# A change to a kernel

A Trainium2 kernel in Tile for eight cores. Each change is traced through the code before it is run; then its result is given, and at the end why.

## The inputs

From the reference program:

~~~python
kernel_name = 'mk_seq_preln_d1_jaxref_r8_98e748'
_drawn_inputs = setup_float32
def setup_float32(seed: int=0):
    np.random.seed(seed)
    _w = jnp.asarray
    def _L0_attn_setup():
        import jax, jax.numpy as jnp
        import numpy as np
        FEATS = 128
        HEAD = 16
        HEAD_DIM = FEATS // HEAD
        EPS = 1e-12
        def _l2norm(t):
            n = jnp.sqrt(jnp.sum(t * t, axis=-1, keepdims=True))
            return t / jnp.maximum(n, EPS)
        key = jax.random.key(0)
        ks = jax.random.split(key, 10)
        s = 0.02
        inp = {'x': jax.random.normal(ks[0], (4, 256, FEATS), dtype=jnp.float32), 'Wq': jax.random.normal(ks[1], (FEATS, FEATS), dtype=jnp.float32) * s, 'bq': jnp.zeros((FEATS,), dtype=jnp.float32), 'Wk': jax.random.normal(ks[2], (FEATS, FEATS), dtype=jnp.float32) * s, 'bk': jnp.zeros((FEATS,), dtype=jnp.float32), 'Wv': jax.random.normal(ks[3], (FEATS, FEATS), dtype=jnp.float32) * s, 'bv': jnp.zeros((FEATS,), dtype=jnp.float32), 'Wo': jax.random.normal(ks[4], (FEATS, FEATS), dtype=jnp.float32) * s, 'bo': jnp.zeros((FEATS,), dtype=jnp.float32), 'm': jnp.full((HEAD,), 0.5, dtype=jnp.float32)}
        return inp
    _L0_attn_in = _L0_attn_setup()
    def _L0_ffn_setup():
        import jax, jax.numpy as jnp
        import numpy as np
        B, S, H, E, K = (4, 256, 128, 8, 2)
        F = 4 * H
        key = jax.random.key(0)
        ks = jax.random.split(key, 6)
        s_h = 1.0 / np.sqrt(H)
        s_f = 1.0 / np.sqrt(F)
        return {'x': jax.random.normal(ks[0], (B, S, H), dtype=jnp.float32), 'Wg': jax.random.uniform(ks[1], (E, H), minval=-s_h, maxval=s_h, dtype=jnp.float32), 'w1': jax.random.uniform(ks[2], (E, H, F), minval=-s_h, maxval=s_h, dtype=jnp.float32), 'b1': jax.random.uniform(ks[3], (E, F), minval=-s_h, maxval=s_h, dtype=jnp.float32), 'w2': jax.random.uniform(ks[4], (E, F, H), minval=-s_f, maxval=s_f, dtype=jnp.float32), 'b2': jax.random.uniform(ks[5], (E, H), minval=-s_f, maxval=s_f, dtype=jnp.float32)}
    _L0_ffn_in = _L0_ffn_setup()
    _d = {'L0_attn_x': _L0_attn_in['x'], 'L0_attn_Wq': _L0_attn_in['Wq'], 'L0_attn_bq': _L0_attn_in['bq'], 'L0_attn_Wk': _L0_attn_in['Wk'], 'L0_attn_bk': _L0_attn_in['bk'], 'L0_attn_Wv': _L0_attn_in['Wv'], 'L0_attn_bv': _L0_attn_in['bv'], 'L0_attn_Wo': _L0_attn_in['Wo'], 'L0_attn_bo': _L0_attn_in['bo'], 'L0_attn_m': _L0_attn_in['m'], 'L0_ffn_Wg': _L0_ffn_in['Wg'], 'L0_ffn_w1': _L0_ffn_in['w1'], 'L0_ffn_b1': _L0_ffn_in['b1'], 'L0_ffn_w2': _L0_ffn_in['w2'], 'L0_ffn_b2': _L0_ffn_in['b2']}
    _x0 = _d['L0_attn_x']
    _d['L0_attn_x'] = jax.random.normal(jax.random.fold_in(jax.random.key(0), 1), (16, 256, 128), dtype=_x0.dtype)
    del _x0
    return _d
def setup_float32(seed=0):
    import zlib
    import numpy as np
    out = dict(_drawn_inputs(seed))
    spreads = {'L0_attn_bq': (0.0, 0.597),
     'L0_attn_bk': (0.0, 0.298),
     'L0_attn_bv': (0.0, 0.297),
     'L0_attn_bo': (0.0, 0.1),
     'L0_attn_m': (0.5, 0.6)}
    factors = {'L0_attn_Wk': 3.393, 'L0_attn_Wv': 3.557, 'L0_ffn_b1': 8.0, 'L0_ffn_b2': 6.768}
    for name, (base, spread) in spreads.items():
        noise = np.random.default_rng([zlib.crc32(name.encode()), seed]).standard_normal(out[name].shape)
        drawn = base * np.exp(spread * noise) if base else spread * noise
        out[name] = jnp.asarray(drawn.astype(out[name].dtype))
    for name, factor in factors.items():
        out[name] = (out[name] * factor).astype(out[name].dtype)
    return out
def setup_inputs():
    return {k: jnp.asarray(v).astype(jnp.bfloat16) for k, v in setup_float32(0).items()}
~~~

## The kernel

This version passes the check below.

~~~python
import math
import concourse.bass as bass
import concourse.tile as tile
from concourse import mybir
from concourse.kernels.custom_comms.mesh import tile_mesh_allgather_device
F32 = mybir.dt.float32
BF = mybir.dt.bfloat16
ALU = mybir.AluOpType
ACTF = mybir.ActivationFunctionType
AX = mybir.AxisListType
def input_shard_spec():
    return {"L0_attn_x": (("core_a", "core_b", "hbm"), None, None)}
def kernel(tc: tile.TileContext, ins: dict, outs: list) -> None:
    nc = tc.nc
    ins = {k: v[:] for k, v in ins.items()}
    out = outs[0][:]
    x = ins["L0_attn_x"]
    E, C, NT = 8, 4, 4
    ctx = []
    def pool(name, **kw):
        p = tc.tile_pool(name=name, **kw)
        ctx.append(p)
        return p.__enter__()
    cst = pool("cst", bufs=1)
    wk = pool("wk", bufs=1)
    gp = pool("gp", bufs=6)
    xt = cst.tile([128, 2, 2, 128], BF, name="xt")
    nc.sync.dma_start(out=xt[:], in_=x.rearrange("b (p j) f -> p b j f", j=2))
    wqkv = cst.tile([128, 3, 128], BF, name="wqkv")
    nc.scalar.dma_start(out=wqkv[:, 0, :], in_=ins["L0_attn_Wq"])
    nc.scalar.dma_start(out=wqkv[:, 1, :], in_=ins["L0_attn_Wk"])
    nc.scalar.dma_start(out=wqkv[:, 2, :], in_=ins["L0_attn_Wv"])
    wo = cst.tile([128, 128], BF, name="wo")
    brow = cst.tile([1, 4, 128], BF, name="brow")
    for i, n in enumerate(["bq", "bk", "bv", "bo"]):
        nc.sync.dma_start(out=brow[:, i, :], in_=ins["L0_attn_" + n].unsqueeze(0))
    mcol = cst.tile([16, 1], BF, name="mcol")
    nc.sync.dma_start(out=mcol[:], in_=ins["L0_attn_m"].unsqueeze(1))
    wg = cst.tile([8, 128], BF, name="wg")
    b1r = cst.tile([8, 512], BF, name="b1r")
    b2r = cst.tile([8, 128], BF, name="b2r")
    w1 = cst.tile([128, 8, 512], BF, name="w1")
    w2 = cst.tile([128, 8, 4, 128], BF, name="w2")
    nc.sync.dma_start(out=wo[:], in_=ins["L0_attn_Wo"])
    nc.sync.dma_start(out=wg[:], in_=ins["L0_ffn_Wg"])
    nc.sync.dma_start(out=b1r[:], in_=ins["L0_ffn_b1"])
    nc.sync.dma_start(out=b2r[:], in_=ins["L0_ffn_b2"])
    w1v = ins["L0_ffn_w1"].rearrange("e h f -> h e f")
    w2v = ins["L0_ffn_w2"].rearrange("e (p c) h -> p e c h", c=4)
    for g in range(4):
        nc.sync.dma_start(out=w1[:, 2 * g : 2 * g + 2, :], in_=w1v[:, 2 * g : 2 * g + 2, :])
        nc.sync.dma_start(out=w2[:, 2 * g : 2 * g + 2], in_=w2v[:, 2 * g : 2 * g + 2])
    ident = cst.tile([128, 128], BF, name="ident")
    nc.vector.memset(ident[:], 1.0)
    nc.gpsimd.affine_select(out=ident[:], in_=ident[:], pattern=[[1, 128]], compare_op=ALU.is_equal,
                            fill=0.0, base=0, channel_multiplier=-1)
    eh = cst.tile([16, 128], BF, name="eh")
    nc.vector.memset(eh[:], 1.0)
    nc.gpsimd.affine_select(out=eh[:], in_=eh[:], pattern=[[1, 128]], compare_op=ALU.is_ge,
                            fill=0.0, base=0, channel_multiplier=-8)
    nc.gpsimd.affine_select(out=eh[:], in_=eh[:], pattern=[[-1, 128]], compare_op=ALU.is_ge,
                            fill=0.0, base=7, channel_multiplier=8)
    ones = cst.tile([1, 512], BF, name="ones")
    nc.vector.memset(ones[:], 1.0)
    ps = pool("ps", bufs=1, space=bass.MemoryType.PSUM)
    th = wk.tile([16, 1], F32, name="th")
    cpw = wk.tile([16, 2], F32, name="cpw")
    nc.vector.memset(cpw[:, 0:1], 1.0 / math.e)
    nc.vector.memset(cpw[:, 1:2], 1.0 / 256.0)
    sh = wk.tile([16, 1], F32, name="sh")
    nc.gpsimd.tensor_tensor(th[:], cpw[:, 0:1], mcol[:], ALU.pow)
    nc.vector.tensor_scalar(th[:], th[:], 1.0, None, ALU.add)
    nc.vector.reciprocal(th[:], th[:])
    nc.gpsimd.tensor_tensor(sh[:], cpw[:, 1:2], th[:], ALU.pow)
    esc = wk.tile([16, 128], F32, name="esc")
    nc.vector.tensor_scalar(esc[:], eh[:], sh[:], None, ALU.mult)
    eh32 = wk.tile([16, 128], F32, name="eh32")
    nc.vector.tensor_copy(eh32[:], eh[:])
    p_m = ps.tile([128, 512], F32, name="p_m", tag="misc", bufs=2)
    nc.tensor.matmul(p_m[:, 0:128], esc[:], eh32[:], start=True, stop=True)
    nc.tensor.matmul(p_m[:, 128:256], eh[:], eh[:], start=True, stop=True)
    smask = wk.tile([128, 128], F32, name="smask")
    nc.vector.tensor_copy(smask[:], p_m[:, 0:128])
    bones = wk.tile([128, 128], BF, name="bones")
    nc.vector.tensor_copy(bones[:], p_m[:, 128:256])
    p_w = ps.tile([128, 5, 8], BF, name="p_w", tag="misc", bufs=2)
    nc.tensor.transpose(p_w[:, 4, :], wg[:], ident[:8, :8])
    b1v = b1r[:].rearrange("e (p c) -> e p c", c=4)
    for c in range(C):
        nc.tensor.transpose(p_w[:, c, :], b1v[:, :, c], ident[:8, :8])
    b1t = cst.tile([128, 5, 8], F32, name="b1t")
    nc.vector.tensor_copy(b1t[:], p_w[:])
    wgt = cst.tile([128, 8], BF, name="wgt")
    nc.vector.tensor_copy(wgt[:], p_w[:, 4, :])
    mhalf = cst.tile([128, 4], F32, name="mhalf")
    nc.vector.memset(mhalf[:], -0.5)
    def layernorm(src, dst, nm):
        st = wk.tile([128, 4, 6], F32, name="st" + nm)
        mv = wk.tile([128, 4, 2], F32, name="mv" + nm)
        rs = wk.tile([128, 4], F32, name="rs" + nm)
        for t in range(NT):
            nc.vector.bn_stats(out=st[:, t, :], in_=src[t])
            nc.vector.bn_aggr(out=mv[:, t, :], in_=st[:, t, :])
        nc.vector.tensor_scalar(rs[:], mv[:, :, 1], 1e-5, None, ALU.add)
        nc.gpsimd.tensor_tensor(rs[:], rs[:], mhalf[:], ALU.pow)
        for t in range(NT):
            nc.vector.tensor_scalar(dst[t], src[t], mv[:, t, 0:1], rs[:, t : t + 1], ALU.subtract, ALU.mult)
    xs = [xt[:, t // 2, t % 2, :] for t in range(NT)]
    xh = wk.tile([128, 4, 128], BF, name="xh")
    layernorm(xs, [xh[:, t, :] for t in range(NT)], "1")
    p_t = ps.tile([128, 512], BF, name="p_t", tag="misc", bufs=2)
    for t in range(NT):
        nc.tensor.transpose(p_t[:, t * 128 : (t + 1) * 128], xh[:, t, :], ident[:])
    xT = wk.tile([128, 512], BF, name="xT")
    nc.scalar.copy(xT[:], p_t[:])
    p_q = ps.tile([128, 512], F32, name="p_q", tag="eo", bufs=2)
    nc.tensor.matmul(p_q[:], wqkv[:, 0, :], xT[:], start=True, stop=False)
    nc.tensor.matmul(p_q[:], brow[:, 0, :], ones[:], start=False, stop=True)
    p_kv = [ps.tile([128, 2, 256], F32, name=f"p_kv{i}", tag="h", bufs=4) for i in range(2)]
    for t in range(NT):
        o = p_kv[t // 2][:, t % 2, :]
        nc.tensor.matmul(o, xT[:, t * 128 : (t + 1) * 128], wqkv[:, 1:3, :], start=True, stop=False)
        nc.tensor.matmul(o, ones[:, 0:128], brow[:, 1:3, :], start=False, stop=True)
    sqk = wk.tile([128, 4, 128], F32, name="sqk")
    ssk = wk.tile([128, 4, 16], F32, name="ssk")
    kh = wk.tile([128, 4, 128], BF, name="kh")
    vv = wk.tile([128, 4, 128], BF, name="vv")
    for i in range(2):
        nc.scalar.activation(sqk[:, 2 * i : 2 * i + 2, :], p_kv[i][:, :, 0:128], ACTF.Square)
        nc.scalar.copy(vv[:, 2 * i : 2 * i + 2, :], p_kv[i][:, :, 128:256])
        nc.vector.tensor_reduce(ssk[:, 2 * i : 2 * i + 2, :],
                                sqk[:, 2 * i : 2 * i + 2, :].rearrange("p t (h d) -> p t h d", d=8), AX.X, ALU.add)
        nc.scalar.activation(ssk[:, 2 * i : 2 * i + 2, :], ssk[:, 2 * i : 2 * i + 2, :], ACTF.Sqrt)
        nc.vector.reciprocal(ssk[:, 2 * i : 2 * i + 2, :], ssk[:, 2 * i : 2 * i + 2, :])
        for j in range(2):
            nc.vector.scalar_tensor_tensor(
                kh[:, 2 * i + j, :].rearrange("p (h d) -> p h d", d=8),
                ssk[:, 2 * i + j, :].unsqueeze(2).to_broadcast([128, 16, 8]), 1e12,
                p_kv[i][:, j, 0:128].rearrange("p (h d) -> p h d", d=8), ALU.min, ALU.mult)
    sqq = wk.tile([128, 512], BF, name="sqq")
    nc.scalar.activation(sqq[:], p_q[:], ACTF.Square)
    p_s = ps.tile([128, 512], F32, name="p_s", tag="misc", bufs=2)
    nc.tensor.matmul(p_s[:], bones[:], sqq[:], start=True, stop=True)
    rq = wk.tile([128, 512], F32, name="rq")
    nc.scalar.activation(rq[:], p_s[:], ACTF.Sqrt)
    qh = wk.tile([128, 512], BF, name="qh")
    nc.vector.reciprocal(rq[:], rq[:])
    nc.vector.scalar_tensor_tensor(qh[:], rq[:], 1e12, p_q[:], ALU.min, ALU.mult)
    p_vk = ps.tile([128, 2, 128], F32, name="p_vk", tag="misc", bufs=2)
    vkm = wk.tile([128, 2, 128], BF, name="vkm")
    mb = wk.tile([128, 2, 128], BF, name="mb")
    p_mb = ps.tile([128, 2, 128], F32, name="p_mb", tag="misc", bufs=2)
    for b in range(2):
        for j in range(2):
            nc.tensor.matmul(p_vk[:, b, :], vv[:, 2 * b + j, :], kh[:, 2 * b + j, :], start=(j == 0), stop=(j == 1))
    nc.vector.tensor_tensor(vkm[:], p_vk[:], smask[:].unsqueeze(1).to_broadcast([128, 2, 128]), ALU.mult)
    for b in range(2):
        nc.tensor.matmul(p_mb[:, b, :], vkm[:, b, :], wo[:], start=True, stop=True)
    nc.vector.tensor_copy(mb[:], p_mb[:])
    p_y = ps.tile([128, 4, 128], F32, name="p_y", tag="eo", bufs=2)
    for t in range(NT):
        nc.tensor.matmul(p_y[:, t, :], qh[:, t * 128 : (t + 1) * 128], mb[:, t // 2, :], start=True, stop=False)
        nc.tensor.matmul(p_y[:, t, :], ones[:, 0:128], brow[:, 3, :], start=False, stop=True)
    x1 = wk.tile([128, 4, 128], F32, name="x1")
    nc.vector.tensor_tensor(x1[:], p_y[:], xt[:].rearrange("p b j f -> p (b j) f"), ALU.add)
    xh2 = wk.tile([128, 4, 128], BF, name="xh2")
    layernorm([x1[:, t, :] for t in range(NT)], [xh2[:, t, :] for t in range(NT)], "2")
    p_t2 = ps.tile([128, 512], BF, name="p_t2", tag="misc", bufs=2)
    for t in range(NT):
        nc.tensor.transpose(p_t2[:, t * 128 : (t + 1) * 128], xh2[:, t, :], ident[:])
    xT2 = wk.tile([128, 512], BF, name="xT2")
    nc.vector.tensor_copy(xT2[:], p_t2[:])
    p_g = ps.tile([128, 4, 8], F32, name="p_g", tag="misc", bufs=2)
    for t in range(NT):
        nc.tensor.matmul(p_g[:, t, :], xT2[:, t * 128 : (t + 1) * 128], wgt[:], start=True, stop=True)
    lg = wk.tile([128, 4, 8], F32, name="lg")
    nc.vector.tensor_copy(lg[:], p_g[:])
    mx = wk.tile([128, 4, 8], F32, name="mx")
    for t in range(NT):
        nc.vector.max(out=mx[:, t, :], in_=lg[:, t, :])
    msk = wk.tile([128, 4, 8], F32, name="msk")
    nc.vector.tensor_tensor(msk[:], lg[:], mx[:, :, 1:2].to_broadcast([128, 4, 8]), ALU.is_ge)
    nc.vector.tensor_tensor(lg[:], lg[:], mx[:, :, 0:1].to_broadcast([128, 4, 8]), ALU.subtract)
    ce = wk.tile([128, 4, 8], F32, name="ce")
    nc.vector.memset(ce[:], math.e)
    nc.gpsimd.tensor_tensor(lg[:], ce[:], lg[:], ALU.pow)
    sm = wk.tile([128, 4], F32, name="sm")
    nc.vector.tensor_reduce(sm[:], lg[:], AX.X, ALU.add)
    nc.vector.reciprocal(sm[:], sm[:])
    nc.vector.tensor_tensor(lg[:], lg[:], msk[:], ALU.mult)
    gate = wk.tile([128, 4, 8], F32, name="gate")
    nc.vector.tensor_tensor(gate[:], lg[:], sm[:].unsqueeze(2).to_broadcast([128, 4, 8]), ALU.mult)
    gbf = wk.tile([128, 4, 8], BF, name="gbf")
    nc.vector.tensor_copy(gbf[:], gate[:])
    p_gt = ps.tile([8, 512], BF, name="p_gt", tag="misc", bufs=2)
    for t in range(NT):
        nc.tensor.transpose(p_gt[:, t * 128 : (t + 1) * 128], gbf[:, t, :], ident[:])
    gT = wk.tile([8, 512], BF, name="gT")
    nc.vector.tensor_copy(gT[:], p_gt[:])
    p_b2 = ps.tile([128, 4, 128], F32, name="p_b2", tag="misc", bufs=2)
    for t in range(NT):
        nc.tensor.matmul(p_b2[:, t, :], gT[:, t * 128 : (t + 1) * 128], b2r[:], start=True, stop=True)
    acc = wk.tile([128, 4, 128], F32, name="acc")
    nc.vector.tensor_tensor(acc[:], p_b2[:], x1[:], ALU.add)
    mine = wk.tile([128, 4, 128], BF, name="mine")
    w1x = w1[:].rearrange("h e (p c) -> h e c p", c=4)
    for e in range(E):
        p_e = ps.tile([128, 4, 128], F32, name="p_e", tag="eo", bufs=2)
        gs = []
        for c in range(C):
            p_h = ps.tile([128, 512], F32, name="p_h", tag="h", bufs=4)
            nc.tensor.matmul(p_h[:], w1x[:, e, c, :], xT2[:], start=True, stop=True)
            g = gp.tile([128, 512], BF, name="g")
            nc.scalar.activation(g[:], p_h[:], ACTF.Gelu, bias=b1t[:, c, e : e + 1])
            gs.append(g)
        for t in range(NT):
            for c in range(C):
                nc.tensor.matmul(p_e[:, t, :], gs[c][:, t * 128 : (t + 1) * 128], w2[:, e, c, :],
                                 start=(c == 0), stop=(c == C - 1))
        for t in range(NT):
            dst = mine if e == E - 1 else acc
            nc.vector.scalar_tensor_tensor(dst[:, t, :], p_e[:, t, :], gate[:, t, e : e + 1], acc[:, t, :],
                                           ALU.mult, ALU.add)
    every = cst.tile([128, 8, 512], BF, name="every")
    tile_mesh_allgather_device(tc, every[:], mine[:].rearrange("p t f -> p (t f)"), "R p f -> S p R f",
                               replica_groups=[list(range(8))])
    ov = out.rearrange("(r b) (p j) f -> p r b j f", r=8, j=2)
    ev = every[:].rearrange("p r (b j f) -> p r b j f", b=2, j=2)
    for r in range(8):
        nc.sync.dma_start(out=ov[:, r], in_=ev[:, r])
    for p in reversed(ctx):
        p.__exit__(None, None, None)
~~~

## The check

Each version is built for the chip and then run in the instruction-level simulator with its race detector on. The run must end, and the outputs must be finite and agree with the reference within bounds. A version can fail by a data race, a semaphore race, a deadlock, NaN or inf, wrong values, a read of memory that it has not written, or a refusal by the build. The simulator fills memory that was never written with NaN and refuses most reads of bytes that still belong to an earlier tile. Tile gives a tile its slot at its first write; tiles of one tag take their slots in the order in which the code first writes them, while other ready work may be reordered; a deadlock over slots is found when the kernel is built. The race detector takes semaphore waits and drains, with what follows from them, as order. Queue order serves between TensorE's matmuls and transposes, except in the row-tile case below; on another engine it does not order a compute instruction's write after an earlier compute instruction's read, whatever the distance. It also counts as data races, when nothing orders them, two engines on one PSUM bank and 32-partition quadrant, reads included; two matmuls from different row tiles of one tiling mode into one bank and quadrant; and two Pool instructions in which different Q7 cores both read or both write the same 16 partitions, the cores being counted from each operand's start partition. A wait on an engine's compute instruction covers its earlier compute instructions. Most reads of SBUF or PSUM bytes last written under another tensor's name are refused, padding included.

## Change 1, to the kernel above

~~~diff
--- before.py
+++ after.py
@@ -1,13 +1,13 @@
-import math
 import concourse.bass as bass
 import concourse.tile as tile
 from concourse import mybir
-from concourse.kernels.custom_comms.mesh import tile_mesh_allgather_device
+from concourse.libnrt import PhysicalAddress, get_dma_mask_from_physical, logical_to_physical_core_id
 F32 = mybir.dt.float32
 BF = mybir.dt.bfloat16
 ALU = mybir.AluOpType
 ACTF = mybir.ActivationFunctionType
 AX = mybir.AxisListType
+ENG = mybir.EngineType
 def input_shard_spec():
     return {"L0_attn_x": (("core_a", "core_b", "hbm"), None, None)}
 def kernel(tc: tile.TileContext, ins: dict, outs: list) -> None:
@@ -15,41 +15,53 @@
     ins = {k: v[:] for k, v in ins.items()}
     out = outs[0][:]
     x = ins["L0_attn_x"]
-    E, C, NT = 8, 4, 4
+    E, C = 8, 4
     ctx = []
     def pool(name, **kw):
         p = tc.tile_pool(name=name, **kw)
         ctx.append(p)
         return p.__enter__()
     cst = pool("cst", bufs=1)
-    wk = pool("wk", bufs=1)
-    gp = pool("gp", bufs=6)
+    wk = pool("wk", bufs=2)
+    gp = pool("gp", bufs=3)
+    ps = pool("ps", bufs=2, space=bass.MemoryType.PSUM)
+    every = cst.tile([128, 2, 8, 256], BF, name="every")
+    ov = out.rearrange("(r b) (p j) f -> b p r (j f)", r=8, j=2)
     xt = cst.tile([128, 2, 2, 128], BF, name="xt")
-    nc.sync.dma_start(out=xt[:], in_=x.rearrange("b (p j) f -> p b j f", j=2))
     wqkv = cst.tile([128, 3, 128], BF, name="wqkv")
-    nc.scalar.dma_start(out=wqkv[:, 0, :], in_=ins["L0_attn_Wq"])
-    nc.scalar.dma_start(out=wqkv[:, 1, :], in_=ins["L0_attn_Wk"])
-    nc.scalar.dma_start(out=wqkv[:, 2, :], in_=ins["L0_attn_Wv"])
     wo = cst.tile([128, 128], BF, name="wo")
     brow = cst.tile([1, 4, 128], BF, name="brow")
-    for i, n in enumerate(["bq", "bk", "bv", "bo"]):
-        nc.sync.dma_start(out=brow[:, i, :], in_=ins["L0_attn_" + n].unsqueeze(0))
     mcol = cst.tile([16, 1], BF, name="mcol")
-    nc.sync.dma_start(out=mcol[:], in_=ins["L0_attn_m"].unsqueeze(1))
     wg = cst.tile([8, 128], BF, name="wg")
-    b1r = cst.tile([8, 512], BF, name="b1r")
     b2r = cst.tile([8, 128], BF, name="b2r")
     w1 = cst.tile([128, 8, 512], BF, name="w1")
+    w1c = cst.tile([128, 8, 512], BF, name="w1c")
+    w1p = cst.tile([128, 8, 512], BF, name="w1p")
     w2 = cst.tile([128, 8, 4, 128], BF, name="w2")
-    nc.sync.dma_start(out=wo[:], in_=ins["L0_attn_Wo"])
-    nc.sync.dma_start(out=wg[:], in_=ins["L0_ffn_Wg"])
-    nc.sync.dma_start(out=b1r[:], in_=ins["L0_ffn_b1"])
-    nc.sync.dma_start(out=b2r[:], in_=ins["L0_ffn_b2"])
     w1v = ins["L0_ffn_w1"].rearrange("e h f -> h e f")
     w2v = ins["L0_ffn_w2"].rearrange("e (p c) h -> p e c h", c=4)
-    for g in range(4):
-        nc.sync.dma_start(out=w1[:, 2 * g : 2 * g + 2, :], in_=w1v[:, 2 * g : 2 * g + 2, :])
-        nc.sync.dma_start(out=w2[:, 2 * g : 2 * g + 2], in_=w2v[:, 2 * g : 2 * g + 2])
+    nc.sync.dma_start(out=xt[:], in_=x.rearrange("b (p j) f -> p b j f", j=2))
+    nc.sync.dma_start(out=wqkv[:, 1, :], in_=ins["L0_attn_Wk"])
+    nc.sync.dma_start(out=wqkv[:, 2, :], in_=ins["L0_attn_Wv"])
+    nc.sync.dma_start(out=wqkv[:, 0, :], in_=ins["L0_attn_Wq"])
+    nc.gpsimd.dma_start(out=mcol[:], in_=ins["L0_attn_m"].unsqueeze(1))
+    for i, n in enumerate(["bq", "bk", "bv", "bo"]):
+        nc.gpsimd.dma_start(out=brow[:, i, :], in_=ins["L0_attn_" + n].unsqueeze(0))
+    def load_w1(a, b):
+        nc.sync.dma_start(out=w1[:, a:b, :], in_=w1v[:, a:b, :])
+        nc.sync.dma_start(out=w1c[:, a:b, :], in_=w1v[127:128, a:b, :].to_broadcast([128, b - a, 512]))
+    load_w1(0, 2)
+    nc.sync.dma_start(out=wo[:], in_=ins["L0_attn_Wo"])
+    nc.sync.dma_start(out=w1p[127:128, :, :], in_=ins["L0_ffn_b1"].unsqueeze(0))
+    nc.sync.dma_start(out=wg[:], in_=ins["L0_ffn_Wg"])
+    nc.sync.dma_start(out=b2r[:], in_=ins["L0_ffn_b2"])
+    load_w1(2, 4)
+    nc.sync.dma_start(out=w2[:, 0:2], in_=w2v[:, 0:2])
+    load_w1(4, 6)
+    nc.sync.dma_start(out=w2[:, 2:4], in_=w2v[:, 2:4])
+    load_w1(6, 8)
+    nc.sync.dma_start(out=w2[:, 4:6], in_=w2v[:, 4:6])
+    nc.sync.dma_start(out=w2[:, 6:8], in_=w2v[:, 6:8])
     ident = cst.tile([128, 128], BF, name="ident")
     nc.vector.memset(ident[:], 1.0)
     nc.gpsimd.affine_select(out=ident[:], in_=ident[:], pattern=[[1, 128]], compare_op=ALU.is_equal,
@@ -60,173 +72,276 @@
                             fill=0.0, base=0, channel_multiplier=-8)
     nc.gpsimd.affine_select(out=eh[:], in_=eh[:], pattern=[[-1, 128]], compare_op=ALU.is_ge,
                             fill=0.0, base=7, channel_multiplier=8)
-    ones = cst.tile([1, 512], BF, name="ones")
+    ones = cst.tile([1, 256], BF, name="ones")
     nc.vector.memset(ones[:], 1.0)
-    ps = pool("ps", bufs=1, space=bass.MemoryType.PSUM)
-    th = wk.tile([16, 1], F32, name="th")
-    cpw = wk.tile([16, 2], F32, name="cpw")
-    nc.vector.memset(cpw[:, 0:1], 1.0 / math.e)
+    eps = cst.tile([128, 1], F32, name="eps")
+    nc.vector.memset(eps[:], 1e-5)
+    mhalf = cst.tile([128, 2], F32, name="mhalf")
+    nc.vector.memset(mhalf[:], -0.5)
+    cpw = cst.tile([16, 2], F32, name="cpw")
+    nc.vector.memset(cpw[:, 0:1], 0.36787944117144233)
     nc.vector.memset(cpw[:, 1:2], 1.0 / 256.0)
-    sh = wk.tile([16, 1], F32, name="sh")
-    nc.gpsimd.tensor_tensor(th[:], cpw[:, 0:1], mcol[:], ALU.pow)
-    nc.vector.tensor_scalar(th[:], th[:], 1.0, None, ALU.add)
-    nc.vector.reciprocal(th[:], th[:])
-    nc.gpsimd.tensor_tensor(sh[:], cpw[:, 1:2], th[:], ALU.pow)
-    esc = wk.tile([16, 128], F32, name="esc")
-    nc.vector.tensor_scalar(esc[:], eh[:], sh[:], None, ALU.mult)
-    eh32 = wk.tile([16, 128], F32, name="eh32")
-    nc.vector.tensor_copy(eh32[:], eh[:])
-    p_m = ps.tile([128, 512], F32, name="p_m", tag="misc", bufs=2)
-    nc.tensor.matmul(p_m[:, 0:128], esc[:], eh32[:], start=True, stop=True)
-    nc.tensor.matmul(p_m[:, 128:256], eh[:], eh[:], start=True, stop=True)
-    smask = wk.tile([128, 128], F32, name="smask")
-    nc.vector.tensor_copy(smask[:], p_m[:, 0:128])
-    bones = wk.tile([128, 128], BF, name="bones")
-    nc.vector.tensor_copy(bones[:], p_m[:, 128:256])
-    p_w = ps.tile([128, 5, 8], BF, name="p_w", tag="misc", bufs=2)
-    nc.tensor.transpose(p_w[:, 4, :], wg[:], ident[:8, :8])
-    b1v = b1r[:].rearrange("e (p c) -> e p c", c=4)
-    for c in range(C):
-        nc.tensor.transpose(p_w[:, c, :], b1v[:, :, c], ident[:8, :8])
-    b1t = cst.tile([128, 5, 8], F32, name="b1t")
-    nc.vector.tensor_copy(b1t[:], p_w[:])
+    xT2 = [cst.tile([128, 256], BF, name=f"xT2{b}") for b in range(2)]
+    for b in range(2):
+        nc.gpsimd.memset(xT2[b][:], 1.0)
+    smask = cst.tile([128, 128], F32, name="smask")
+    bones = cst.tile([128, 128], BF, name="bones")
     wgt = cst.tile([128, 8], BF, name="wgt")
-    nc.vector.tensor_copy(wgt[:], p_w[:, 4, :])
-    mhalf = cst.tile([128, 4], F32, name="mhalf")
-    nc.vector.memset(mhalf[:], -0.5)
-    def layernorm(src, dst, nm):
-        st = wk.tile([128, 4, 6], F32, name="st" + nm)
-        mv = wk.tile([128, 4, 2], F32, name="mv" + nm)
-        rs = wk.tile([128, 4], F32, name="rs" + nm)
-        for t in range(NT):
-            nc.vector.bn_stats(out=st[:, t, :], in_=src[t])
-            nc.vector.bn_aggr(out=mv[:, t, :], in_=st[:, t, :])
-        nc.vector.tensor_scalar(rs[:], mv[:, :, 1], 1e-5, None, ALU.add)
-        nc.gpsimd.tensor_tensor(rs[:], rs[:], mhalf[:], ALU.pow)
-        for t in range(NT):
-            nc.vector.tensor_scalar(dst[t], src[t], mv[:, t, 0:1], rs[:, t : t + 1], ALU.subtract, ALU.mult)
-    xs = [xt[:, t // 2, t % 2, :] for t in range(NT)]
-    xh = wk.tile([128, 4, 128], BF, name="xh")
-    layernorm(xs, [xh[:, t, :] for t in range(NT)], "1")
-    p_t = ps.tile([128, 512], BF, name="p_t", tag="misc", bufs=2)
-    for t in range(NT):
-        nc.tensor.transpose(p_t[:, t * 128 : (t + 1) * 128], xh[:, t, :], ident[:])
-    xT = wk.tile([128, 512], BF, name="xT")
-    nc.scalar.copy(xT[:], p_t[:])
-    p_q = ps.tile([128, 512], F32, name="p_q", tag="eo", bufs=2)
-    nc.tensor.matmul(p_q[:], wqkv[:, 0, :], xT[:], start=True, stop=False)
-    nc.tensor.matmul(p_q[:], brow[:, 0, :], ones[:], start=False, stop=True)
-    p_kv = [ps.tile([128, 2, 256], F32, name=f"p_kv{i}", tag="h", bufs=4) for i in range(2)]
-    for t in range(NT):
-        o = p_kv[t // 2][:, t % 2, :]
-        nc.tensor.matmul(o, xT[:, t * 128 : (t + 1) * 128], wqkv[:, 1:3, :], start=True, stop=False)
-        nc.tensor.matmul(o, ones[:, 0:128], brow[:, 1:3, :], start=False, stop=True)
-    sqk = wk.tile([128, 4, 128], F32, name="sqk")
-    ssk = wk.tile([128, 4, 16], F32, name="ssk")
-    kh = wk.tile([128, 4, 128], BF, name="kh")
-    vv = wk.tile([128, 4, 128], BF, name="vv")
-    for i in range(2):
-        nc.scalar.activation(sqk[:, 2 * i : 2 * i + 2, :], p_kv[i][:, :, 0:128], ACTF.Square)
-        nc.scalar.copy(vv[:, 2 * i : 2 * i + 2, :], p_kv[i][:, :, 128:256])
-        nc.vector.tensor_reduce(ssk[:, 2 * i : 2 * i + 2, :],
-                                sqk[:, 2 * i : 2 * i + 2, :].rearrange("p t (h d) -> p t h d", d=8), AX.X, ALU.add)
-        nc.scalar.activation(ssk[:, 2 * i : 2 * i + 2, :], ssk[:, 2 * i : 2 * i + 2, :], ACTF.Sqrt)
-        nc.vector.reciprocal(ssk[:, 2 * i : 2 * i + 2, :], ssk[:, 2 * i : 2 * i + 2, :])
+    th = cst.tile([16, 1], F32, name="th")
+    sh = cst.tile([16, 1], F32, name="sh")
+    esc = cst.tile([16, 128], F32, name="esc")
+    eh32 = cst.tile([16, 128], F32, name="eh32")
+    xT = cst.tile([128, 512], BF, name="xT")
+    def misc(shape, dt, name):
+        return ps.tile(shape, dt, name=name, tag="misc", bufs=2)
+    guard = tc.manual_schedule(engines={ENG.PE, ENG.Activation, ENG.DVE})
+    guard.__enter__()
+    nc.scalar.preload_act_table_set("natural_log_exp_and_others")
+    def head_scale():
+        nc.gpsimd.tensor_tensor(th[:], cpw[:, 0:1], mcol[:], ALU.pow)
+        nc.vector.tensor_scalar(th[:], th[:], 1.0, None, ALU.add)
+        nc.vector.reciprocal(th[:], th[:])
+        nc.gpsimd.tensor_tensor(sh[:], cpw[:, 1:2], th[:], ALU.pow)
+        nc.vector.tensor_scalar(esc[:], eh[:], sh[:], None, ALU.mult)
+    p_m = ps.tile([128, 2, 128], F32, name="p_m", tag="eo", bufs=2)
+    def consts_a():
+        nc.vector.tensor_copy(eh32[:], eh[:])
+        nc.tensor.matmul(p_m[:, 1, :], eh[:], eh[:], start=True, stop=True)
+        nc.vector.tensor_copy(bones[:], p_m[:, 1, :])
+    def consts_b():
+        nc.tensor.matmul(p_m[:, 0, :], esc[:], eh32[:], start=True, stop=True)
+        nc.vector.tensor_copy(smask[:], p_m[:, 0, :])
+    p_wg = ps.tile([128, 8], BF, name="p_wg", tag="eo", bufs=2)
+    def consts_c():
+        nc.tensor.transpose(p_wg[:], wg[:], ident[:8, :8])
+        nc.vector.tensor_copy(wgt[:], p_wg[:])
+    S = [dict(), dict()]
+    def ln1(b):
+        s = S[b]
+        st = wk.tile([128, 2, 6], F32, name="st1")
+        mv = wk.tile([128, 2, 2], F32, name="mv1")
+        rs = wk.tile([128, 2], F32, name="rs1")
+        xh = wk.tile([128, 2, 128], BF, name="xh1")
+        for j in range(2):
+            nc.vector.bn_stats(out=st[:, j, :], in_=xt[:, b, j, :])
+        for j in range(2):
+            nc.vector.bn_aggr(out=mv[:, j, :], in_=st[:, j, :])
+        nc.scalar.activation(rs[:], mv[:, :, 1], ACTF.Ln, bias=eps[:])
+        nc.scalar.activation(rs[:], rs[:], ACTF.Exp, scale=-0.5)
+        s.update(mv=mv, rs=rs, xh=xh)
+    def ln1_norm(b):
+        s = S[b]
+        mv, rs, xh = s["mv"], s["rs"], s["xh"]
+        nc.vector.tensor_scalar(xh[:, 0, :], xt[:, b, 0, :], mv[:, 0, 0:1], rs[:, 0:1], ALU.subtract, ALU.mult)
+        nc.gpsimd.tensor_scalar(xh[:, 1, :], xt[:, b, 1, :], mv[:, 1, 0:1], rs[:, 1:2], ALU.subtract, ALU.mult)
+    def tp1(b):
+        p_t = misc([128, 256], BF, "p_t")
+        for j in range(2):
+            nc.tensor.transpose(p_t[:, j * 128 : (j + 1) * 128], S[b]["xh"][:, j, :], ident[:])
+        nc.scalar.copy(xT[:, b * 256 : (b + 1) * 256], p_t[:])
+    def qkv(b):
+        xb = xT[:, b * 256 : (b + 1) * 256]
+        p_kv = ps.tile([128, 2, 256], F32, name="p_kv", tag="h", bufs=2)
+        p_q = ps.tile([128, 2, 256], F32, name="p_q", tag="eo", bufs=2)
+        for j in range(2):
+            nc.tensor.matmul(p_kv[:, j, :], ones[:, 0:128], brow[:, 1:3, :], start=True, stop=False)
+            nc.tensor.matmul(p_kv[:, j, :], xb[:, j * 128 : (j + 1) * 128], wqkv[:, 1:3, :], start=False, stop=True)
+        nc.tensor.matmul(p_q[:, 0, :], brow[:, 0, :], ones[:], start=True, stop=False)
+        nc.tensor.matmul(p_q[:, 0, :], wqkv[:, 0, :], xb, start=False, stop=True)
+        S[b].update(p_kv=p_kv, p_q=p_q)
+    def norms(b):
+        s = S[b]
+        p_kv, p_q = s["p_kv"], s["p_q"]
+        sqk = wk.tile([128, 2, 128], F32, name="sqk")
+        ssk = wk.tile([128, 2, 16], F32, name="ssk")
+        kh = wk.tile([128, 2, 128], BF, name="kh")
+        vv = wk.tile([128, 2, 128], BF, name="vv")
+        sqq = wk.tile([128, 256], BF, name="sqq")
+        rq = wk.tile([128, 256], F32, name="rq")
+        qh = wk.tile([128, 256], BF, name="qh")
+        nc.scalar.activation(sqk[:], p_kv[:, :, 0:128], ACTF.Square)
+        nc.scalar.activation(sqq[:], p_q[:, 0, :], ACTF.Square)
+        nc.vector.tensor_reduce(ssk[:], sqk[:].rearrange("p t (h d) -> p t h d", d=8), AX.X, ALU.add)
+        nc.tensor.matmul(p_q[:, 1, :], bones[:], sqq[:], start=True, stop=True)
+        nc.scalar.activation(ssk[:], ssk[:], ACTF.Ln)
+        nc.scalar.activation(ssk[:], ssk[:], ACTF.Exp, scale=-0.5)
+        nc.scalar.copy(vv[:], p_kv[:, :, 128:256])
+        nc.scalar.activation(rq[:], p_q[:, 1, :], ACTF.Ln)
+        nc.scalar.activation(rq[:], rq[:], ACTF.Exp, scale=-0.5)
         for j in range(2):
             nc.vector.scalar_tensor_tensor(
-                kh[:, 2 * i + j, :].rearrange("p (h d) -> p h d", d=8),
-                ssk[:, 2 * i + j, :].unsqueeze(2).to_broadcast([128, 16, 8]), 1e12,
-                p_kv[i][:, j, 0:128].rearrange("p (h d) -> p h d", d=8), ALU.min, ALU.mult)
-    sqq = wk.tile([128, 512], BF, name="sqq")
-    nc.scalar.activation(sqq[:], p_q[:], ACTF.Square)
-    p_s = ps.tile([128, 512], F32, name="p_s", tag="misc", bufs=2)
-    nc.tensor.matmul(p_s[:], bones[:], sqq[:], start=True, stop=True)
-    rq = wk.tile([128, 512], F32, name="rq")
-    nc.scalar.activation(rq[:], p_s[:], ACTF.Sqrt)
-    qh = wk.tile([128, 512], BF, name="qh")
-    nc.vector.reciprocal(rq[:], rq[:])
-    nc.vector.scalar_tensor_tensor(qh[:], rq[:], 1e12, p_q[:], ALU.min, ALU.mult)
-    p_vk = ps.tile([128, 2, 128], F32, name="p_vk", tag="misc", bufs=2)
-    vkm = wk.tile([128, 2, 128], BF, name="vkm")
-    mb = wk.tile([128, 2, 128], BF, name="mb")
-    p_mb = ps.tile([128, 2, 128], F32, name="p_mb", tag="misc", bufs=2)
+                kh[:, j, :].rearrange("p (h d) -> p h d", d=8),
+                ssk[:, j, :].unsqueeze(2).to_broadcast([128, 16, 8]), 1e12,
+                p_kv[:, j, 0:128].rearrange("p (h d) -> p h d", d=8), ALU.min, ALU.mult)
+        s.update(kh=kh, vv=vv, qh=qh, rq=rq)
+    def kv_m(b):
+        s = S[b]
+        vkm = wk.tile([128, 128], BF, name="vkm")
+        mb = wk.tile([128, 128], BF, name="mb")
+        p_vm = misc([128, 2, 128], F32, "p_vm")
+        p_y = misc([128, 2, 128], F32, "p_y")
+        for j in range(2):
+            nc.tensor.matmul(p_vm[:, 0, :], s["vv"][:, j, :], s["kh"][:, j, :], start=(j == 0), stop=(j == 1))
+        nc.vector.tensor_tensor(vkm[:], p_vm[:, 0, :], smask[:], ALU.mult)
+        nc.vector.scalar_tensor_tensor(s["qh"][:], s["rq"][:], 1e12, s["p_q"][:, 0, :], ALU.min, ALU.mult)
+        nc.tensor.matmul(p_vm[:, 1, :], vkm[:], wo[:], start=True, stop=True)
+        nc.tensor.matmul(p_y[:], ones[:, 0:128], brow[:, 3:4, :].to_broadcast([1, 2, 128]), start=True, stop=False)
+        nc.tensor.matmul(p_y[:], ident[:], xt[:, b], start=False, stop=False)
+        nc.scalar.copy(mb[:], p_vm[:, 1, :])
+        for j in range(2):
+            nc.tensor.matmul(p_y[:, j, :], s["qh"][:, j * 128 : (j + 1) * 128], mb[:], start=False, stop=(j == 1))
+        s.update(p_y=p_y)
+    def ln2(b, on_act):
+        s = S[b]
+        p_y = s["p_y"]
+        st = wk.tile([128, 2, 6], F32, name="st2")
+        mv = wk.tile([128, 2, 2], F32, name="mv2")
+        rs = wk.tile([128, 2], F32, name="rs2")
+        xh = wk.tile([128, 2, 128], BF, name="xh2")
+        for j in range(2):
+            nc.vector.bn_stats(out=st[:, j, :], in_=p_y[:, j, :])
+        for j in range(2):
+            nc.vector.bn_aggr(out=mv[:, j, :], in_=st[:, j, :])
+        if on_act:
+            nc.scalar.activation(rs[:], mv[:, :, 1], ACTF.Ln, bias=eps[:])
+            nc.scalar.activation(rs[:], rs[:], ACTF.Exp, scale=-0.5)
+        else:
+            nc.vector.tensor_scalar(rs[:], mv[:, :, 1], 1e-5, None, ALU.add)
+            nc.gpsimd.tensor_tensor(rs[:], rs[:], mhalf[:], ALU.pow)
+        for j in range(2):
+            nc.vector.tensor_scalar(xh[:, j, :], p_y[:, j, :], mv[:, j, 0:1], rs[:, j : j + 1], ALU.subtract, ALU.mult)
+        p_t2 = misc([128, 256], BF, "p_t2")
+        for j in range(2):
+            nc.tensor.transpose(p_t2[:, j * 128 : (j + 1) * 128], xh[:, j, :], ident[:])
+        nc.vector.tensor_copy(xT2[b][0:127, :], p_t2[0:127, :])
+        xg = wk.tile([128, 256], BF, name="xg")
+        nc.vector.tensor_copy(xg[:], p_t2[:])
+        x1s = wk.tile([128, 2, 128], F32, name="x1s")
+        nc.vector.tensor_copy(x1s[:], p_y[:])
+        s.update(xg=xg, x1s=x1s)
+    def gate_a(b):
+        s = S[b]
+        p_g = misc([128, 2, 8], F32, "p_g")
+        for j in range(2):
+            nc.tensor.matmul(p_g[:, j, :], s["xg"][:, j * 128 : (j + 1) * 128], wgt[:], start=True, stop=True)
+        mx = wk.tile([128, 2, 8], F32, name="mx")
+        msk = wk.tile([128, 2, 8], F32, name="msk")
+        d = wk.tile([128, 2, 8], F32, name="d")
+        t = wk.tile([128, 2, 8], F32, name="t")
+        for j in range(2):
+            nc.vector.max(out=mx[:, j, :], in_=p_g[:, j, :])
+        nc.vector.tensor_tensor(d[:], p_g[:], mx[:, :, 0:1].to_broadcast([128, 2, 8]), ALU.subtract)
+        nc.vector.tensor_tensor(msk[:], p_g[:], mx[:, :, 1:2].to_broadcast([128, 2, 8]), ALU.is_ge)
+        nc.scalar.activation(t[:], d[:], ACTF.Tanh, scale=0.5)
+        s.update(msk=msk, t=t, d=d)
+    def gate_b(b):
+        s = S[b]
+        msk, t, d = s["msk"], s["t"], s["d"]
+        sm = wk.tile([128, 2], F32, name="sm")
+        gate = wk.tile([128, 2, 8], F32, name="gate")
+        gbf = wk.tile([128, 2, 8], BF, name="gbf")
+        gT = wk.tile([8, 256], BF, name="gT")
+        nc.vector.tensor_scalar(d[:], t[:], -1.0, 1.0, ALU.mult, ALU.add)
+        nc.vector.reciprocal(d[:], d[:])
+        nc.vector.scalar_tensor_tensor(d[:], t[:], 1.0, d[:], ALU.add, ALU.mult)
+        nc.vector.tensor_reduce(sm[:], d[:], AX.X, ALU.add)
+        nc.vector.reciprocal(sm[:], sm[:])
+        nc.vector.tensor_tensor(d[:], d[:], msk[:], ALU.mult)
+        nc.vector.tensor_tensor(gate[:], d[:], sm[:].unsqueeze(2).to_broadcast([128, 2, 8]), ALU.mult)
+        nc.vector.tensor_copy(gbf[:], gate[:])
+        s.update(gate=gate, gbf=gbf, gT=gT)
+    def gate_c(b):
+        s = S[b]
+        p_gt = misc([8, 256], BF, "p_gt")
+        for j in range(2):
+            nc.tensor.transpose(p_gt[:, j * 128 : (j + 1) * 128], s["gbf"][:, j, :], ident[:])
+        nc.vector.tensor_copy(s["gT"][:], p_gt[:])
+        p_b2 = misc([128, 2, 128], F32, "p_b2")
+        for j in range(2):
+            nc.tensor.matmul(p_b2[:, j, :], s["gT"][:, j * 128 : (j + 1) * 128], b2r[:], start=True, stop=True)
+        nc.vector.tensor_tensor(s["x1s"][:], p_b2[:], s["x1s"][:], ALU.add)
+    w1x = w1p[:].rearrange("h e (p c) -> h e c p", c=4)
+    def prep(e):
+        nc.gpsimd.tensor_tensor(w1p[0:127, e, :], w1[0:127, e, :], w1c[0:127, e, :], ALU.subtract)
+    def up(b, e):
+        p_h = ps.tile([128, 4, 256], F32, name="p_h", tag="h", bufs=2)
+        for c in range(C):
+            nc.tensor.matmul(p_h[:, c, :], w1x[:, e, c, :], xT2[b][:], start=True, stop=True)
+        g = gp.tile([128, 4, 256], BF, name="g")
+        nc.scalar.activation(g[:], p_h[:], ACTF.Gelu)
+        return g
+    def down(b, e, g):
+        s = S[b]
+        p_e = ps.tile([128, 2, 128], F32, name="p_e", tag="eo", bufs=2)
+        for j in range(2):
+            for c in range(C):
+                nc.tensor.matmul(p_e[:, j, :], g[:, c, j * 128 : (j + 1) * 128], w2[:, e, c, :],
+                                 start=(c == 0), stop=(c == C - 1))
+        for j in range(2):
+            dst = s["mine"] if e == E - 1 else s["x1s"]
+            nc.vector.scalar_tensor_tensor(dst[:, j, :], p_e[:, j, :], s["gate"][:, j, e : e + 1], s["x1s"][:, j, :],
+                                           ALU.mult, ALU.add)
+    def send(b, cc, sem):
+        mine = S[b]["mine"]
+        for arm in tc.SwitchCoreId([ENG.Pool, ENG.SP], n=256):
+            rank = arm.logical % 8
+            base = arm.logical - rank
+            if rank == 0:
+                total = 0
+                for r in range(1, 8):
+                    src = logical_to_physical_core_id(base + r, arm.node_id_4, trn_type="TRN2")
+                    total += bin(get_dma_mask_from_physical(src, arm.pa.phys)).count("1")
+                nc.sync.dma_start(out=ov[b, :, 0, :], in_=mine[:].rearrange("p j f -> p (j f)"))
+                cc.wait_entry_barrier(synchronizes=[every[:, b, 1:8, :]])
+                cc.wait_inc(sem, total, acquire=[every[:, b, 1:8, :]])
+                nc.sync.dma_start(out=ov[b, :, 1:8, :], in_=every[:, b, 1:8, :])
+            else:
+                dst = logical_to_physical_core_id(base, arm.node_id_4, trn_type="TRN2")
+                pa = PhysicalAddress.from_phys(dst)
+                cc.remote_dma(every[:, b, rank, :], mine[:].rearrange("p j f -> p (j f)"), remote_sem=sem,
+                              pid=pa.pnc, routing_id=pa.rid,
+                              dma_engine_mask=get_dma_mask_from_physical(arm.pa.phys, dst))
     for b in range(2):
-        for j in range(2):
-            nc.tensor.matmul(p_vk[:, b, :], vv[:, 2 * b + j, :], kh[:, 2 * b + j, :], start=(j == 0), stop=(j == 1))
-    nc.vector.tensor_tensor(vkm[:], p_vk[:], smask[:].unsqueeze(1).to_broadcast([128, 2, 128]), ALU.mult)
-    for b in range(2):
-        nc.tensor.matmul(p_mb[:, b, :], vkm[:, b, :], wo[:], start=True, stop=True)
-    nc.vector.tensor_copy(mb[:], p_mb[:])
-    p_y = ps.tile([128, 4, 128], F32, name="p_y", tag="eo", bufs=2)
-    for t in range(NT):
-        nc.tensor.matmul(p_y[:, t, :], qh[:, t * 128 : (t + 1) * 128], mb[:, t // 2, :], start=True, stop=False)
-        nc.tensor.matmul(p_y[:, t, :], ones[:, 0:128], brow[:, 3, :], start=False, stop=True)
-    x1 = wk.tile([128, 4, 128], F32, name="x1")
-    nc.vector.tensor_tensor(x1[:], p_y[:], xt[:].rearrange("p b j f -> p (b j) f"), ALU.add)
-    xh2 = wk.tile([128, 4, 128], BF, name="xh2")
-    layernorm([x1[:, t, :] for t in range(NT)], [xh2[:, t, :] for t in range(NT)], "2")
-    p_t2 = ps.tile([128, 512], BF, name="p_t2", tag="misc", bufs=2)
-    for t in range(NT):
-        nc.tensor.transpose(p_t2[:, t * 128 : (t + 1) * 128], xh2[:, t, :], ident[:])
-    xT2 = wk.tile([128, 512], BF, name="xT2")
-    nc.vector.tensor_copy(xT2[:], p_t2[:])
-    p_g = ps.tile([128, 4, 8], F32, name="p_g", tag="misc", bufs=2)
-    for t in range(NT):
-        nc.tensor.matmul(p_g[:, t, :], xT2[:, t * 128 : (t + 1) * 128], wgt[:], start=True, stop=True)
-    lg = wk.tile([128, 4, 8], F32, name="lg")
-    nc.vector.tensor_copy(lg[:], p_g[:])
-    mx = wk.tile([128, 4, 8], F32, name="mx")
-    for t in range(NT):
-        nc.vector.max(out=mx[:, t, :], in_=lg[:, t, :])
-    msk = wk.tile([128, 4, 8], F32, name="msk")
-    nc.vector.tensor_tensor(msk[:], lg[:], mx[:, :, 1:2].to_broadcast([128, 4, 8]), ALU.is_ge)
-    nc.vector.tensor_tensor(lg[:], lg[:], mx[:, :, 0:1].to_broadcast([128, 4, 8]), ALU.subtract)
-    ce = wk.tile([128, 4, 8], F32, name="ce")
-    nc.vector.memset(ce[:], math.e)
-    nc.gpsimd.tensor_tensor(lg[:], ce[:], lg[:], ALU.pow)
-    sm = wk.tile([128, 4], F32, name="sm")
-    nc.vector.tensor_reduce(sm[:], lg[:], AX.X, ALU.add)
-    nc.vector.reciprocal(sm[:], sm[:])
-    nc.vector.tensor_tensor(lg[:], lg[:], msk[:], ALU.mult)
-    gate = wk.tile([128, 4, 8], F32, name="gate")
-    nc.vector.tensor_tensor(gate[:], lg[:], sm[:].unsqueeze(2).to_broadcast([128, 4, 8]), ALU.mult)
-    gbf = wk.tile([128, 4, 8], BF, name="gbf")
-    nc.vector.tensor_copy(gbf[:], gate[:])
-    p_gt = ps.tile([8, 512], BF, name="p_gt", tag="misc", bufs=2)
-    for t in range(NT):
-        nc.tensor.transpose(p_gt[:, t * 128 : (t + 1) * 128], gbf[:, t, :], ident[:])
-    gT = wk.tile([8, 512], BF, name="gT")
-    nc.vector.tensor_copy(gT[:], p_gt[:])
-    p_b2 = ps.tile([128, 4, 128], F32, name="p_b2", tag="misc", bufs=2)
-    for t in range(NT):
-        nc.tensor.matmul(p_b2[:, t, :], gT[:, t * 128 : (t + 1) * 128], b2r[:], start=True, stop=True)
-    acc = wk.tile([128, 4, 128], F32, name="acc")
-    nc.vector.tensor_tensor(acc[:], p_b2[:], x1[:], ALU.add)
-    mine = wk.tile([128, 4, 128], BF, name="mine")
-    w1x = w1[:].rearrange("h e (p c) -> h e c p", c=4)
-    for e in range(E):
-        p_e = ps.tile([128, 4, 128], F32, name="p_e", tag="eo", bufs=2)
-        gs = []
-        for c in range(C):
-            p_h = ps.tile([128, 512], F32, name="p_h", tag="h", bufs=4)
-            nc.tensor.matmul(p_h[:], w1x[:, e, c, :], xT2[:], start=True, stop=True)
-            g = gp.tile([128, 512], BF, name="g")
-            nc.scalar.activation(g[:], p_h[:], ACTF.Gelu, bias=b1t[:, c, e : e + 1])
-            gs.append(g)
-        for t in range(NT):
-            for c in range(C):
-                nc.tensor.matmul(p_e[:, t, :], gs[c][:, t * 128 : (t + 1) * 128], w2[:, e, c, :],
-                                 start=(c == 0), stop=(c == C - 1))
-        for t in range(NT):
-            dst = mine if e == E - 1 else acc
-            nc.vector.scalar_tensor_tensor(dst[:, t, :], p_e[:, t, :], gate[:, t, e : e + 1], acc[:, t, :],
-                                           ALU.mult, ALU.add)
-    every = cst.tile([128, 8, 512], BF, name="every")
-    tile_mesh_allgather_device(tc, every[:], mine[:].rearrange("p t f -> p (t f)"), "R p f -> S p R f",
-                               replica_groups=[list(range(8))])
-    ov = out.rearrange("(r b) (p j) f -> p r b j f", r=8, j=2)
-    ev = every[:].rearrange("p r (b j f) -> p r b j f", b=2, j=2)
-    for r in range(8):
-        nc.sync.dma_start(out=ov[:, r], in_=ev[:, r])
+        S[b]["mine"] = cst.tile([128, 2, 128], BF, name=f"mine{b}")
+    with tc.collective(replica_groups=[list(range(8))], shared_outs=[every[:]], sems=2) as cc:
+        consts_a()
+        ln1(0)
+        ln1_norm(0)
+        ln1(1)
+        tp1(0)
+        ln1_norm(1)
+        head_scale()
+        qkv(0)
+        consts_b()
+        norms(0)
+        tp1(1)
+        kv_m(0)
+        qkv(1)
+        ln2(0, True)
+        norms(1)
+        consts_c()
+        nc.scalar.preload_act_table_set("gelu_and_others")
+        for e in range(8):
+            prep(e)
+        kv_m(1)
+        g = up(0, 0)
+        gate_a(0)
+        steps = [(b, e) for b in range(2) for e in range(E)]
+        for i, (b, e) in enumerate(steps):
+            if i == 0:
+                gate_b(0)
+                gate_c(0)
+            if i == 1:
+                ln2(1, False)
+            if i == 2:
+                gate_a(1)
+                gate_b(1)
+                gate_c(1)
+            nxt = up(*steps[i + 1]) if i + 1 < len(steps) else None
+            down(b, e, g)
+            if e == E - 1:
+                send(b, cc, cc.sems[b])
+            g = nxt
+    guard.__exit__(None, None, None)
     for p in reversed(ctx):
         p.__exit__(None, None, None)
~~~

### Trace

1. The diff, hunk by hunk.
   - Imports: the all-gather helper goes, and physical-core helpers and `ENG` come in.
   - Pools: `wk` gets 2 buffers, `gp` 3, `ps` 2. `every` becomes `[128, 2, 8, 256]` and is allocated first. `ov` is re-viewed with `b` leading.
   - Loads: `b1r` is gone. New tiles are `w1c` (row 127 of w1 broadcast) and `w1p`, whose row 127 receives `L0_ffn_b1`.
   - Constants: `eps`, and `xT2[b]` filled with 1.0. `manual_schedule` covers PE, Activation and DVE.
   - Attention is split per batch. Ln and Exp replace Sqrt and reciprocal, and residual and bias are accumulated into `p_y`.
   - Gate: Tanh replaces pow. The FFN uses one 2-bank `p_h` per expert and batch.
   - Output: ranks 1 to 7 send to rank 0, with one semaphore per batch, and rank 0 stores.

2. Does the folded bias give the same hidden values? `xh` is normalised without an affine term, so its 128 features sum to zero and feature 127 equals minus the sum of the rest. Then sum over f of w1[f]·xh[f] equals the sum over f<127 of (w1[f] − w1[127])·xh[f]. `prep` writes exactly that to `w1p[0:127]`. Row 127 of `xT2` keeps the 1.0 of the memset, because the later copy covers only `[0:127, :]`, and it multiplies b1. The bf16 sum of `xh` misses zero by a few hundredths, times weights up to 0.088, which is small. Every row of `w1p` has a writer under its own name. The gate uses `xg`, all 128 rows, so routing is not affected.

3. PSUM space. `p_h` is 4·256·4 = 4096 bytes, two banks, and two buffers take 4 banks. `misc` takes 2 and `eo` 2, so 8 in all. Each `p_h[:, c, :]` is 1 KiB and stays inside one bank.

4. Accumulation bits in `p_y`. The first matmul writes all 256 columns with `start=True`, `ident` adds `xt[:, b]`, and two matmuls add into halves with `start=False`. The Trainium skill's PSUM page says a matmul without the first flag adds where the bit is set, and that the last flag has no effect, so `stop=(j == 1)` is harmless to values. No other start falls in that bank meanwhile: `p_vm` is another tile. In `p_kv`, the start for j=1 comes after j=0 has completed its two matmuls. In `p_q`, column half 1 starts after `sqq` has been formed, and half 0 is only read afterwards. These sums stand.

5. Slots of `misc` in order of first write: `p_t`(0), `p_t`(1), `p_vm`(0), `p_y`(0), `p_t2`(0), `p_vm`(1), `p_y`(1), `p_g`(0), `p_gt`(0), `p_b2`(0), `p_t2`(1), `p_g`(1), `p_gt`(1), `p_b2`(1). Can `p_gt`(0) be blocked by `p_y`(1), which is read only in `ln2(1, False)` at i=1? At i=0 one slot holds `p_y`(1). The other held `p_g`(0), last read by the `msk` comparison in `gate_a(0)`. A slot taken from the free ones is that second slot, so `p_gt` goes there, then `p_b2` after the `gT` copy, then `p_t2`(1) after the `x1s` add. No cycle arises with free-slot allocation.

6. Slots of `eo`: `p_m`, `p_q`(0), `p_q`(1), `p_wg`, then the `p_e` tiles. `p_q`(1) needs `p_m`, whose last reader is the `smask` copy in `consts_b`, issued before. `p_wg` needs `p_q`(0), last read for `qh` in `kv_m(0)`, also before. For `h`: `p_kv`(0), `p_kv`(1), then `up(0,0)` and `up(0,1)`, and both `p_kv` tiles end in `norms`. In a middle trip, i=8, `up(1,1)` waits for the Gelu of (0,7), already done. At i=15 no `up` remains. `gp` holds at most two live `g` of three.

7. In-order queues of PE, ACT and DVE. In `kv_m`: PE gives `p_vm[:,0]`, DVE gives `vkm` and then `qh`, PE gives `p_vm[:,1]` and the start of `p_y`, ACT gives `mb`, and PE finishes. In `ln2(0, True)`: DVE statistics, two ACT steps, DVE `xh`, PE transposes, DVE copies. Pool supplies `sh`, `xh[:, 1, :]` and `prep`, none needing later work of the three. Each wait points backwards in the code.

8. Operands. GpSimd touches no PSUM: `ln1_norm` reads `xt`, `mv` and `rs` in SBUF, and `prep` reads SBUF. Every new Pool operand starts at partition 0, so core assignments agree. Each DVE two-tensor form has at most one PSUM input: `ssk` with `p_kv`, `p_vm` with `smask`, `rq` with `p_q`, `p_g` with `mx`, `p_b2` with `x1s`, `p_e` with `x1s`. The DVE and ACT reads of one `p_kv` bank lie in one tile, which the framework serialises by bank.

9. Numbers. exp(−0.5·ln(s)) equals 1/sqrt(s). The sums of squares are positive for these inputs. With t = tanh(d/2), (1+t)/(1−t) equals exp(d); d ≤ 0 keeps 1−t at or above 1, and the top entry gives 1, so `sm` is at least 1. Finite throughout. The ACT order is Ln, Exp and Square before the gelu preload, Gelu and Tanh after it; `ln2(1, False)` avoids Ln and Exp.

10. The send. Rank 0 expects `total`, the popcount of the mask from each of seven sources to itself; each sender uses the mask from itself to the same destination, so the argument order agrees. Batch 0 and batch 1 have separate semaphores and separate halves `every[:, b]`, so an early increment for one batch cannot fill the other's wait. Each sender writes `every[:, b, rank, :]`, and rank 0 reads 1:8 only after `wait_inc` with `acquire`. Its own rows come from `mine`. `mine` is a separate constant tile per batch, so no send source is overwritten.

11. Is rank 0's `every` exposed to a remote write before it is ready? No other instruction uses that tile before the sends, and `shared_outs` names it to the collective. How `remote_dma` waits for readiness, and whether two calls of `wait_entry_barrier` suffice, is not shown here. Ranks 1 to 7 store nothing to `out`. Whether their copies are compared is likewise not shown.

12. The riskiest new access is the remote write into `every`, closed on printed lines by `cc.wait_inc(sem, total, acquire=...)` with one semaphore per batch. Next is the `misc` slot for `p_gt`(0), closed by the last read of `p_g`(0). Residual doubt lies in the collective's unseen handshake and rank-0-only output. A pass is expected.

Verdict before the run: it passes the check (chance of passing: 66 in 100).

### Result

The version passed the check.

## Why change 1 passed

A near version deadlocked:

~~~text
concourse.bass_interp.DeadlockException: Deadlock detected!
Tile p_g_343 (needed by I-344, InstMatmult from kernel.py::225) is waiting for a slot of tag 'misc' of pool 'ps' (bufs=2); all of that tag's slots are held by p_y_252, p_y_323.
If the tiles on a line above must be live at the same time, raise bufs= for their tag or give some of them another tag.
Core 0, ins I-345, InstMatmult from kernel.py::225 deadlocked waiting for instruction I-344, InstMatmult from kernel.py::225 to start in instruction I-345
Core 0, ins I-350, InstMax from kernel.py::231 deadlocked waiting for instruction I-344, InstMatmult from kernel.py::225 to complete in instruction I-350
[cut]
~~~

From that version to this one (the hunks that bear on the fault; one other is left out):

~~~diff
--- before.py
+++ after.py
@@ -218,5 +217,7 @@
         xg = wk.tile([128, 256], BF, name="xg")
         nc.vector.tensor_copy(xg[:], p_t2[:])
-        s.update(xg=xg)
+        x1s = wk.tile([128, 2, 128], F32, name="x1s")
+        nc.vector.tensor_copy(x1s[:], p_y[:])
+        s.update(xg=xg, x1s=x1s)
     def gate_a(b):
         s = S[b]
@@ -241,5 +242,4 @@
         gbf = wk.tile([128, 2, 8], BF, name="gbf")
         gT = wk.tile([8, 256], BF, name="gT")
-        x1s = wk.tile([128, 2, 128], F32, name="x1s")
         nc.vector.tensor_scalar(d[:], t[:], -1.0, 1.0, ALU.mult, ALU.add)
         nc.vector.reciprocal(d[:], d[:])
@@ -250,5 +250,5 @@
         nc.vector.tensor_tensor(gate[:], d[:], sm[:].unsqueeze(2).to_broadcast([128, 2, 8]), ALU.mult)
         nc.vector.tensor_copy(gbf[:], gate[:])
-        s.update(gate=gate, gbf=gbf, gT=gT, x1s=x1s)
+        s.update(gate=gate, gbf=gbf, gT=gT)
     def gate_c(b):
         s = S[b]
@@ -257,8 +257,8 @@
             nc.tensor.transpose(p_gt[:, j * 128 : (j + 1) * 128], s["gbf"][:, j, :], ident[:])
         nc.vector.tensor_copy(s["gT"][:], p_gt[:])
-        for j in range(2):
-            nc.tensor.matmul(s["p_y"][:, j, :], s["gT"][:, j * 128 : (j + 1) * 128], b2r[:], start=False, stop=True,
-                             skip_group_check=True)
-        nc.vector.tensor_copy(s["x1s"][:], s["p_y"][:])
+        p_b2 = misc([128, 2, 128], F32, "p_b2")
+        for j in range(2):
+            nc.tensor.matmul(p_b2[:, j, :], s["gT"][:, j * 128 : (j + 1) * 128], b2r[:], start=True, stop=True)
+        nc.vector.tensor_tensor(s["x1s"][:], p_b2[:], s["x1s"][:], ALU.add)
     w1x = w1p[:].rearrange("h e (p c) -> h e c p", c=4)
     def prep(e):
~~~

The easiest place to break was the two-slot `misc` tag. In the near version `p_y` was still needed in `gate_c`: a matmul accumulated `b2r` into `s["p_y"]`, and only then did `nc.vector.tensor_copy(s["x1s"][:], s["p_y"][:])` read it out. `kv_m(1)` is called before `gate_a(0)`, so `p_y` of both batches was live when `p_g` needed a slot. The message says this: `p_g_343` waits for tag `misc`, all slots "held by p_y_252, p_y_323". Batch 0's `p_y` could be released only by `gate_c(0)`, which needs the gate built from `p_g`.

Here `ln2` ends with `nc.vector.tensor_copy(x1s[:], p_y[:])`. That is the last read of `p_y`, so batch 0's slot is free before `kv_m(1)` first writes its `p_vm` and `p_y`. `gate_c` uses its own `p_b2` and adds it to `x1s` in SBUF. While `p_y` of batch 1 waits for `ln2(1, False)`, the other slot passes through `p_g`, `p_gt` and `p_b2`. The first `p_y` matmul starts both halves at once and the later ones add to them, so the sums are right. The deciding rule, from the message and Tile's slot rule, is that a slot stays held until its tile's last access.

On a chip. No chip run of this version is shown, and a pass in the simulator leaves that open.

The trace in hindsight. The forecast was right. Step 5 decided it: it listed the first writes of `misc` in order and found one free slot beside `p_y`(1); it left unsaid that the `x1s` copy in `ln2` releases `p_y`(0).

Step 7 holds in "none needing later work of the three": Pool's `sh` needs `th` from DVE's add and reciprocal, and `xh[:, 1, :]` needs `mv` from DVE and `rs` from ACT, but those producers come earlier in the code, so no cycle follows. Its list of what Pool supplies is incomplete: it leaves out the first pow into `th` and the pow into `rs` in `ln2(1, False)`, which also need only earlier work.

Steps 11 and 12 rested on what is not shown. The pass settles, for this check, the doubts about the entry barrier and about only rank 0 storing `out`.

To carry over. When PSUM tiles of two interleaved batches share a two-slot tag, list the first writes in code order and find each tile's last read: a tile kept open for a late accumulation holds its slot until then.
